# Input, value and output projections moved from fp32 to three-term float32r products, with the weights, transposed input and context split into high and low parts and the step slots rearranged

A Trainium2 kernel in raw Bass, reviewed for correctness before it was run.

## The reference

~~~python
import numpy as np
import jax
import jax.numpy as jnp
def _softmax(x, axis=-1):
    return jax.nn.softmax(x, axis=axis)
def _gelu(x):
    return jax.nn.gelu(x, approximate=True)
def _silu(x):
    return jax.nn.silu(x)
def _sigmoid(x):
    return jax.nn.sigmoid(x)
def _layernorm(x, axis=-1, eps=1e-05):
    m = jnp.mean(x, axis=axis, keepdims=True)
    v = jnp.var(x, axis=axis, keepdims=True)
    return (x - m) / jnp.sqrt(v + eps)
def _scatter_add(tgt, idx, src, axis=0):
    return tgt.at[idx].add(src)
def _segment_sum(src, seg, n):
    return jax.ops.segment_sum(src, seg, n)
kernel_name = 'mk_adj_resnorm_d1_adj_r2_4fe635'
def setup_inputs(seed: int=0):
    np.random.seed(seed)
    _w = jnp.asarray
    def _rec_inputs():
        import jax
        import jax.numpy as jnp
        _gk = jax.random.key(seed)
        x = 7.22e-05 + 1 * jax.random.normal(jax.random.fold_in(_gk, 1), (32, 256, 256), jnp.float32)
        _a = jax.random.bernoulli(jax.random.fold_in(_gk, 2), 0.0625, (32, 256, 256))
        _a = jnp.logical_or(_a, jnp.swapaxes(_a, -1, -2))
        _a = jnp.logical_or(_a, jnp.eye(256, dtype=bool))
        _af = _a.astype(jnp.float32)
        _af = _af * jax.random.uniform(jax.random.fold_in(_gk, 3), (32, 256, 256), jnp.float32, 0.05, 1)
        adj = _af
        return (x, adj)
    x, adj = _rec_inputs()
    def _L0_gnn_setup():
        import jax, jax.numpy as jnp
        import numpy as np
        EMBED_DIM = 256
        NUM_HEADS = 8
        HEAD_DIM = EMBED_DIM // NUM_HEADS
        SCALE = HEAD_DIM ** (-0.5)
        B, S = (16, 512)
        key = jax.random.key(seed)
        ks = jax.random.split(key, 12)
        init = lambda k, shape: jax.random.normal(k, shape, dtype=jnp.float32) * EMBED_DIM ** (-0.5)
        return {'x': jax.random.normal(ks[0], (B, S, EMBED_DIM), dtype=jnp.float32), 'adj_matrix': jax.random.uniform(ks[1], (B, S, S), dtype=jnp.float32), 'bond_matrix': jax.random.uniform(ks[2], (B, S, S), dtype=jnp.float32), 'Wq': init(ks[3], (EMBED_DIM, EMBED_DIM)), 'bq': jnp.zeros((EMBED_DIM,), jnp.float32), 'Wk': init(ks[4], (EMBED_DIM, EMBED_DIM)), 'bk': jnp.zeros((EMBED_DIM,), jnp.float32), 'Wv': init(ks[5], (EMBED_DIM, EMBED_DIM)), 'bv': jnp.zeros((EMBED_DIM,), jnp.float32), 'Wo': init(ks[6], (EMBED_DIM, EMBED_DIM)), 'bo': jnp.zeros((EMBED_DIM,), jnp.float32), 'seq_len': S}
    _L0_gnn_all = _L0_gnn_setup()
    _L0_gnn_in = {k: v for k, v in _L0_gnn_all.items() if k in ('Wq', 'bq', 'Wk', 'bk', 'Wv', 'bv', 'Wo', 'bo')}
    del _L0_gnn_all
    return {'x': x, 'adj': adj, 'L0_gnn_Wq': _L0_gnn_in['Wq'], 'L0_gnn_bq': _L0_gnn_in['bq'], 'L0_gnn_Wk': _L0_gnn_in['Wk'], 'L0_gnn_bk': _L0_gnn_in['bk'], 'L0_gnn_Wv': _L0_gnn_in['Wv'], 'L0_gnn_bv': _L0_gnn_in['bv'], 'L0_gnn_Wo': _L0_gnn_in['Wo'], 'L0_gnn_bo': _L0_gnn_in['bo']}
def reference(x, adj, L0_gnn_Wq, L0_gnn_bq, L0_gnn_Wk, L0_gnn_bk, L0_gnn_Wv, L0_gnn_bv, L0_gnn_Wo, L0_gnn_bo):
    import jax
    import jax.numpy as jnp
    def _L0_gnn_ref(x, adj_matrix, bond_matrix, Wq, bq, Wk, bk, Wv, bv, Wo, bo, seq_len):
        import jax, jax.numpy as jnp
        import numpy as np
        EMBED_DIM = 256
        NUM_HEADS = 8
        HEAD_DIM = EMBED_DIM // NUM_HEADS
        SCALE = HEAD_DIM ** (-0.5)
        B, S = (16, 512)
        b = x.shape[0]
        def proj(W, bias):
            y = jnp.einsum('bse,fe->bsf', x, W) + bias
            return y.reshape(b, seq_len, NUM_HEADS, HEAD_DIM).transpose(0, 2, 1, 3)
        q, k, v = (proj(Wq, bq), proj(Wk, bk), proj(Wv, bv))
        scores = jnp.einsum('bhqd,bhkd->bhqk', q, k) * SCALE
        mask = (adj_matrix + bond_matrix)[:, None, :, :]
        scores = scores * mask
        attn = jax.nn.softmax(scores, axis=-1)
        ctx = jnp.einsum('bhqk,bhkd->bhqd', attn, v)
        ctx = ctx.transpose(0, 2, 1, 3).reshape(b, seq_len, EMBED_DIM)
        return jnp.einsum('bse,fe->bsf', ctx, Wo) + bo
    x = _layernorm(x + _L0_gnn_ref(x, adj, adj, L0_gnn_Wq, L0_gnn_bq, L0_gnn_Wk, L0_gnn_bk, L0_gnn_Wv, L0_gnn_bv, L0_gnn_Wo, L0_gnn_bo, 256), axis=-1)
    return x
_drawn_inputs = setup_inputs
def setup_inputs(seed=0):
    import zlib
    import numpy as np
    out = dict(_drawn_inputs(seed))
    spreads = {'L0_gnn_bq': (0.0, 0.457),
     'L0_gnn_bk': (0.0, 0.57),
     'L0_gnn_bv': (0.0, 0.1),
     'L0_gnn_bo': (0.0, 0.1)}
    factors = {}
    for name, (base, spread) in spreads.items():
        noise = np.random.default_rng([zlib.crc32(name.encode()), seed]).standard_normal(out[name].shape)
        drawn = base * np.exp(spread * noise) if base else spread * noise
        out[name] = jnp.asarray(drawn.astype(out[name].dtype))
    for name, factor in factors.items():
        out[name] = (out[name] * factor).astype(out[name].dtype)
    return out
~~~

## The kernel before

This version passed the check below.

~~~python
from contextlib import ExitStack
import concourse.bass as bass
from concourse import mybir
from concourse.alu_op_type import AluOpType as ALU
ACT = mybir.ActivationFunctionType
F32 = mybir.dt.float32
F32R = mybir.dt.float32r
P = 128
B, S, E = 32, 256, 256
H, D = 8, 32
T = S // P
J = P // D
PAIRS = B // 2
LOW = 64
ROWS = LOW + H
EPS = 1e-5
LOWEST = -3.4028234e38
BODY = 4
FIRST = 3
LOOPS = 6
KQ_SLOTS = {1: 0, 2: 1, 4: 2, 5: 3}
V_SLOTS = {1: 0, 5: 1}
COLUMN_BANKS = 3
BANK_AGE = {0: 2, 1: 2, 2: 5}
def build(nc, x, x_t, adj, adj_t, wq, wk, wv, wo, bq, bk, bv, bo, out):
    ctx = ExitStack()
    with ctx:
        def sb(name, shape, dt=F32):
            return ctx.enter_context(nc.sbuf_tensor(name, shape, dt))
        def bank(name):
            return ctx.enter_context(nc.psum_tensor(name, [P, 512], F32))
        def sem(name):
            return ctx.enter_context(nc.semaphore(name))
        xt = sb("xt", [P, 2, T, 2, S])
        xr = sb("xr", [P, 2, 2, T, E])
        adj_rows = sb("adj_rows", [P, 2, 2, T, S])
        adj_cols = sb("adj_cols", [P, 2, 2, T, S])
        w_q, w_k, w_v, w_o = (sb(f"w_{n}", [P, T, E]) for n in "qkvo")
        b_q, b_k, b_v = (sb(f"b_{n}", [P, T]) for n in "qkv")
        b_o = sb("b_o", [1, E])
        bias = sb("bias", [P, E])
        whole = sb("whole", [P, 2, 512])
        parts = sb("parts", [P, 2, 4, T * 512], F32R)
        stack = sb("stack", [P, 2, 2, J, T * 512], F32R)
        v = sb("v", [P, 2, 2, T, E])
        top = sb("top", [P, 2, T, H])
        cut_top = sb("cut_top", [P, 2, T, ROWS], F32R)
        shift = sb("shift", [ROWS, S], F32R)
        pick = sb("pick", [ROWS, H, P], F32R)
        probs = sb("probs", [P, H, T * S])
        folded = sb("folded", [P, H, S])
        inverse = sb("inverse", [P, S])
        context = sb("context", [P, 2, S])
        y = sb("y", [P, T, E])
        stats = sb("stats", [P, T, 6])
        mean_var = sb("mean_var", [P, T, 2])
        scale = sb("scale", [P, 4, T])
        result = sb("result", [P, 2, T, E])
        ident = sb("ident", [P, P])
        ones = sb("ones", [P, P])
        draft = probs[0:ROWS, 0:2, :].rearrange("p a (b k) -> p (a b) k", k=P)
        row_bank = [bank(f"row_bank{n}") for n in range(2)]
        col_bank = [bank(f"col_bank{n}") for n in range(COLUMN_BANKS)]
        ctx_bank = bank("ctx_bank")
        proj_bank = bank("proj_bank")
        out_bank = bank("out_bank")
        weights_in = sem("weights_in")
        xt_in, x_in, adj_in, adj_t_in, stored = (
            [sem(f"{name}{n}") for n in range(2)] for name in ("xt_in", "x_in", "adj_in", "adj_t_in", "stored"))
        stacked = [[sem(f"stacked{n}_{j}") for j in range(J)] for n in range(2)]
        cleared, drafted, constants = sem("cleared"), sem("drafted"), sem("constants")
        picked = sem("picked")
        bias_made, bias_ready = sem("bias_made"), sem("bias_ready")
        kq_made, kq_high, kq_low = sem("kq_made"), sem("kq_high"), sem("kq_low")
        v_made, v_ready = sem("v_made"), sem("v_ready")
        rows_made, rows_used = sem("rows_made"), sem("rows_used")
        top_high, top_cut, top_turned, shift_ready = (
            sem("top_high"), sem("top_cut"), sem("top_turned"), sem("shift_ready"))
        cols_made, masked, shifted, probs_ready = (
            sem("cols_made"), sem("masked"), sem("shifted"), sem("probs_ready"))
        folded_ready = sem("folded_ready")
        ctx_made, logs_ready, inverted, ctx_ready = sem("ctx_made"), sem("logs_ready"), sem("inverted"), sem("ctx_ready")
        out_made, y_ready, stats_ready, mean_ready = (
            sem("out_made"), sem("y_ready"), sem("stats_ready"), sem("mean_ready"))
        var_added, sd_inverted, scale_ready = sem("var_added"), sem("sd_inverted"), sem("scale_ready")
        passed_dve, passed_pool = sem("passed_dve"), sem("passed_pool")
        x_ready, result_ready = sem("x_ready"), sem("result_ready")
        def flat(tile):
            return tile.rearrange("p a b c -> p (a b c)")
        out_d = out.rearrange("b (t p) e -> b p t e", p=P)
        def wait(eng, what, value):
            if not isinstance(value, int) or value > 0:
                eng.wait_ge(what, value)
        def head(pair, which, o, b):
            j, t = o // T, o % T
            return stack[:, pair % 2, which, j, t * 512 + b * S:t * 512 + (b + 1) * S]
        def stand_apart(eng, passed):
            eng.sem_inc(passed, 1)
        turn = []
        def run_steps(eng, step):
            for g in range(-3, FIRST):
                step(g, g)
            with eng.Fori(0, LOOPS) as u:
                turn.append(u)
                for k in range(FIRST, FIRST + BODY):
                    step(u * BODY + k, k)
            for g in range(FIRST + LOOPS * BODY, B + 2):
                step(g, g)
        def todo(g, k):
            loop = not isinstance(g, int)
            return {
                "rows": loop or 0 <= g + 1 < B,
                "cols": loop or 0 <= g < B,
                "before": loop or 0 <= g - 1 < B,
                "second": loop or 0 <= g - 2 < B,
                "kq": k % 2 == 1 and (loop or (g + 3) // 2 < PAIRS),
                "v": k % 2 == 0 and (loop or (g + 2) // 2 < PAIRS),
            }
        def half(g, k, add):
            return (g + add) // 2 if isinstance(g, int) else turn[-1] * (BODY // 2) + (k + add) // 2
        def nth(pair, kp):
            return pair // 2 if isinstance(pair, int) else turn[-1] + kp // 2
        block = ctx.enter_context(nc.Block())
        @block.sync
        def _(sp):
            for tile, dram in ((w_k, wk), (w_q, wq), (w_v, wv), (w_o, wo)):
                sp.dma_start(tile[:], dram).then_inc(weights_in, 16)
            for tile, dram in ((b_q, bq), (b_k, bk), (b_v, bv), (b_o, bo)):
                sp.dma_start(tile[:], dram).then_inc(weights_in, 16)
            sp.dma_start(flat(xt[:, 0]), x_t[0]).then_inc(xt_in[0], 16)
            def step(g, k):
                if not todo(g, k)["kq"]:
                    return
                pair, kp = half(g, k, 3), (k + 3) // 2
                if not isinstance(g, int) or g + 5 < 2 * PAIRS:
                    wait(sp, v_made, 2 * pair)
                    sp.dma_start(flat(xt[:, (kp + 1) % 2]), x_t[pair + 1]).then_inc(xt_in[(kp + 1) % 2], 16)
                for which in range(2):
                    wait(sp, kq_low, 4 * pair + 2 * which + 2)
                    for j in range(J):
                        wait(sp, cols_made, 8 * g + 2 * j + 2)
                        for group in range(J):
                            part = group % 2 if which == 0 else group // 2
                            sp.dma_start(stack[D * group:D * (group + 1), kp % 2, which, j, :].bitcast(F32),
                                         parts[D * j:D * (j + 1), kp % 2, 2 * which + part, :].bitcast(F32)
                                         ).then_inc(stacked[kp % 2][j], 16)
            run_steps(sp, step)
        @block.tensor
        def _(pe):
            def rows(n, kn, o):
                if o % T == 0:
                    pe.wait_ge(stacked[(kn // 2) % 2][o // T], nth(half(n, kn, -(kn % 2)), kn // 2) * (8 * 16) + 8 * 16)
                wait(pe, rows_used, 8 * n + o - 1)
                q, key = head(kn // 2, 1, o, kn % 2), head(kn // 2, 0, o, kn % 2)
                for t in range(T):
                    last = nc.tensor.matmul(row_bank[o % 2][:, t * S:(t + 1) * S], q[:, t * P:(t + 1) * P], key,
                                            start=(t == 0), stop=True, skip_group_check=True)
                last.then_inc(rows_made, 1)
            def cols(g, k, o):
                wait(pe, probs_ready, 8 * g + o - BANK_AGE.get(o, COLUMN_BANKS) + 1)
                q, key = head(k // 2, 1, o, k % 2), head(k // 2, 0, o, k % 2)
                for t in range(T):
                    last = nc.tensor.matmul(col_bank[o % COLUMN_BANKS][:, t * S:(t + 1) * S],
                                            key[:, t * P:(t + 1) * P], q,
                                            start=(t == 0), stop=True, skip_group_check=True)
                last.then_inc(cols_made, 1)
            def subtract_top(g, o):
                if o == 0:
                    pe.wait_ge(shift_ready, g + 1)
                pe.wait_ge(masked, 8 * g + o + 1)
                nc.tensor.matmul(col_bank[o % COLUMN_BANKS][:], pick[:, o, :],
                                 shift[:].unsqueeze(1).to_broadcast([ROWS, T, S]),
                                 start=False, stop=True, skip_group_check=True).then_inc(shifted, 1)
            def turn_top(g, k):
                pe.wait_ge(top_cut, g + 1)
                wait(pe, y_ready, g - 1)
                for t in range(T):
                    last = nc.tensor.transpose(out_bank[0:ROWS, t * P:(t + 1) * P],
                                               cut_top[:, k % 2, t, :].bitcast(F32), ident[:])
                last.then_inc(top_turned, 1)
            def project_kq(pair, kp, c):
                w = w_k if c < 2 else w_q
                if c == 0:
                    pe.wait_ge(xt_in[kp % 2], nth(pair, kp) * 16 + 16)
                    wait(pe, v_ready, 2 * pair)
                else:
                    pe.wait_ge(kq_high, 4 * pair + c)
                for t in range(T):
                    last = nc.tensor.matmul(proj_bank[:], w[:, t, (c % 2) * P:(c % 2 + 1) * P],
                                            xt[:, kp % 2, t].rearrange("p b s -> p (b s)"),
                                            start=(t == 0), stop=(t == T - 1))
                last.then_inc(kq_made, 1)
            def project_v(pair, kp, b):
                if b == 0:
                    pe.wait_ge(kq_high, 4 * pair + 4)
                else:
                    pe.wait_ge(v_ready, 2 * pair + 1)
                for n in range(T):
                    for t in range(T):
                        last = nc.tensor.matmul(proj_bank[:, n * E:(n + 1) * E],
                                                xt[:, kp % 2, t, b, n * P:(n + 1) * P], w_v[:, t, :],
                                                start=(n == 0 and t == 0), stop=(t == T - 1),
                                                skip_group_check=True)
                last.then_inc(v_made, 1)
            def weigh_v(g, k, half_):
                if half_ == 0:
                    pe.wait_ge(v_ready, g + 1)
                wait(pe, ctx_ready, 2 * g + half_)
                pe.wait_ge(folded_ready, 4 * g + 2 * half_ + 2)
                heads = range(J * half_, J * half_ + J)
                for t in range(T):
                    for o in heads:
                        c = D * (o % J)
                        nc.tensor.matmul(ctx_bank[c:c + D, 0:S], v[:, (k // 2) % 2, k % 2, t, o * D:(o + 1) * D],
                                         probs[:, o, t * S:(t + 1) * S], start=(t == 0), stop=(t == T - 1),
                                         tile_position=(0, c))
                for o in heads:
                    c = D * (o % J)
                    last = nc.tensor.matmul(ctx_bank[c:c + D, S:2 * S], ones[:, 0:D], folded[:, o, :],
                                            start=True, stop=True, tile_position=(0, c))
                last.then_inc(ctx_made, 1)
            def project_out(g):
                pe.wait_ge(ctx_ready, 2 * g + 2)
                if isinstance(g, int) and g + 1 == B:
                    pe.wait_ge(y_ready, g)
                else:
                    pe.wait_ge(shift_ready, g + 2)
                for n in range(T):
                    for f in range(T):
                        last = nc.tensor.matmul(out_bank[:, n * E:(n + 1) * E], context[:, f, n * P:(n + 1) * P],
                                                w_o[:, f, :], start=(n == 0 and f == 0), stop=(f == T - 1),
                                                skip_group_check=True)
                last.then_inc(out_made, 1)
            pe.wait_ge(constants, 1)
            pe.wait_ge(weights_in, 8 * 16)
            nc.tensor.matmul(out_bank[:, 0:E], ones[0:1, :], b_o[:], start=True, stop=False)
            for f in range(T):
                last = nc.tensor.matmul(out_bank[:, 0:E], b_v[:, f:f + 1].to_broadcast([P, P]), w_o[:, f, :],
                                        start=False, stop=(f == T - 1))
            last.then_inc(bias_made, 1)
            pe.wait_ge(bias_ready, 1)
            pe.wait_ge(picked, 1)
            def step(g, k):
                do = todo(g, k)
                for o in range(H):
                    if do["rows"]:
                        rows(g + 1, k + 1, o)
                    if do["cols"]:
                        cols(g, k, o)
                    if o == 0:
                        if do["before"]:
                            subtract_top(g - 1, H - 1)
                        if do["cols"]:
                            turn_top(g, k)
                    elif do["cols"]:
                        subtract_top(g, o - 1)
                    if do["kq"] and o in KQ_SLOTS:
                        project_kq(half(g, k, 3), (k + 3) // 2, KQ_SLOTS[o])
                    if do["v"] and o in V_SLOTS:
                        project_v(half(g, k, 2), (k + 2) // 2, V_SLOTS[o])
                    if o == 3 and do["before"]:
                        weigh_v(g - 1, k - 1, 1)
                    if o == 6 and do["before"]:
                        project_out(g - 1)
                    if o == 7 and do["cols"]:
                        weigh_v(g, k, 0)
            run_steps(pe, step)
        @block.vector
        def _(dve):
            def reduce_rows(n, kn, o):
                if o == 0:
                    dve.wait_ge(adj_in[(kn // 2) % 2], nth(half(n, kn, -(kn % 2)), kn // 2) * 16 + 16)
                dve.wait_ge(rows_made, 8 * n + o + 1)
                stand_apart(dve, passed_dve)
                for t in range(T):
                    tile = row_bank[o % 2][:, t * S:(t + 1) * S]
                    last = nc.vector.tensor_tensor_reduce(
                        tile, tile, adj_rows[:, (kn // 2) % 2, kn % 2, t, :], 1.0, LOWEST, ALU.mult, ALU.max,
                        top[:, kn % 2, t, o:o + 1])
                last.then_inc(rows_used, 1)
            def cut_tops(n, kn):
                dve.wait_ge(rows_used, 8 * n + 8)
                high, low = cut_top[:, kn % 2, :, 0:H], cut_top[:, kn % 2, :, LOW:ROWS]
                nc.vector.tensor_scalar(high, top[:, kn % 2], -1.0, None, ALU.mult).then_inc(top_high, 1)
                dve.wait_ge(top_high, n + 1)
                nc.vector.scalar_tensor_tensor(low, top[:, kn % 2], -1.0, high.bitcast(F32),
                                               ALU.mult, ALU.subtract).then_inc(top_cut, 1)
            def mask_cols(g, k, o):
                if o == 0:
                    dve.wait_ge(adj_t_in[(k // 2) % 2], nth(half(g, k, -(k % 2)), k // 2) * 16 + 16)
                dve.wait_ge(cols_made, 8 * g + o + 1)
                tile = col_bank[o % COLUMN_BANKS][:]
                nc.vector.tensor_tensor(tile, tile, adj_cols[:, (k // 2) % 2, k % 2].rearrange("p t s -> p (t s)"),
                                        ALU.mult).then_inc(masked, 1)
            def scale_context(g, half_):
                dve.wait_ge(inverted, 2 * g + half_ + 1)
                wait(dve, out_made, g)
                nc.vector.tensor_tensor(context[:, half_, :], ctx_bank[:, 0:S], inverse[:],
                                        ALU.mult).then_inc(ctx_ready, 1)
            def add_residual(g, k):
                dve.wait_ge(out_made, g + 1)
                dve.wait_ge(x_ready, g + 1)
                wait(dve, result_ready, g)
                nc.vector.tensor_tensor(y[:].rearrange("p t e -> p (t e)"), out_bank[:],
                                        xr[:, (k // 2) % 2, k % 2].rearrange("p t e -> p (t e)"),
                                        ALU.add).then_inc(y_ready, 1)
            def row_stats(g):
                dve.wait_ge(y_ready, g + 1)
                for t in range(T):
                    last = nc.vector.bn_stats(stats[:, t, :], y[:, t, :])
                last.then_inc(stats_ready, 1)
            def aggregate(g):
                dve.wait_ge(stats_ready, g + 1)
                wait(dve, scale_ready, g)
                stand_apart(dve, passed_dve)
                for t in range(T):
                    last = nc.vector.bn_aggr(mean_var[:, t, :], stats[:, t, :])
                last.then_inc(mean_ready, 1)
            nc.vector.memset(cut_top[:].bitcast(F32), 0.0)
            nc.vector.memset(scale[:, 1, :], -0.5)
            nc.vector.memset(ones[:], 1.0).then_inc(cleared, 1)
            dve.wait_ge(cleared, 1)
            dve.wait_ge(drafted, 3)
            nc.vector.tensor_copy(pick[:], draft).then_inc(picked, 1)
            dve.wait_ge(bias_made, 1)
            nc.vector.tensor_copy(bias[:], out_bank[:, 0:E]).then_inc(bias_ready, 1)
            def step(g, k):
                do = todo(g, k)
                for o in range(H):
                    if do["rows"]:
                        reduce_rows(g + 1, k + 1, o)
                        if o == H - 1:
                            cut_tops(g + 1, k + 1)
                    if do["cols"]:
                        mask_cols(g, k, o)
                    if do["before"]:
                        if o == 1:
                            scale_context(g - 1, 0)
                        if o == 5:
                            scale_context(g - 1, 1)
                        if o == 7:
                            add_residual(g - 1, k - 1)
                    if do["second"]:
                        if o == 0:
                            row_stats(g - 2)
                        if o == 1:
                            aggregate(g - 2)
            run_steps(dve, step)
        @block.scalar
        def _(act):
            def load_masks(pair, kp):
                wait(act, masked, 16 * (pair - 1))
                act.dma_start(flat(adj_rows[:, kp % 2]), adj[pair]).then_inc(adj_in[kp % 2], 16)
                act.dma_start(flat(adj_cols[:, kp % 2]), adj_t[pair]).then_inc(adj_t_in[kp % 2], 16)
            def load_x(pair, kp):
                wait(act, y_ready, 2 * (pair - 1))
                act.dma_start(flat(xr[:, kp % 2]), x[pair]).then_inc(x_in[kp % 2], 16)
            def exp(g, k, o):
                act.wait_ge(shifted, 8 * g + o + 1)
                if o % J == 0:
                    wait(act, ctx_made, 2 * g - 1 + o // J)
                nc.scalar.activation(probs[:, o, :], col_bank[o % COLUMN_BANKS][:], ACT.Exp,
                                     scale=2.0 * float(D) ** -0.5).then_inc(probs_ready, 1)
            def invert(g, half_):
                act.wait_ge(ctx_made, 2 * g + half_ + 1)
                wait(act, ctx_ready, 2 * g + half_)
                nc.scalar.activation(inverse[:], ctx_bank[:, S:2 * S], ACT.Ln).then_inc(logs_ready, 1)
                act.wait_ge(logs_ready, 2 * g + half_ + 1)
                nc.scalar.activation(inverse[:], inverse[:], ACT.Exp, scale=-1.0).then_inc(inverted, 1)
            def copy_shift(g):
                act.wait_ge(top_turned, g + 1)
                nc.scalar.copy(shift[:], out_bank[0:ROWS, 0:S]).then_inc(shift_ready, 1)
            def cut_kq(pair, kp, c):
                act.wait_ge(kq_made, 4 * pair + c + 1)
                wait(act, kq_low, 4 * pair + c - 1)
                b = (b_k if c < 2 else b_q)[:, c % 2:c % 2 + 1]
                nc.scalar.activation(whole[:, c % 2, :], proj_bank[:], ACT.Identity, bias=b)
                nc.scalar.activation(parts[:, kp % 2, 2 * (c // 2), (c % 2) * 512:(c % 2 + 1) * 512],
                                     proj_bank[:], ACT.Identity, bias=b).then_inc(kq_high, 1)
            def copy_v(pair, kp, b):
                act.wait_ge(v_made, 2 * pair + b + 1)
                nc.scalar.copy(v[:, kp % 2, b].rearrange("p t e -> p (t e)"), proj_bank[:]).then_inc(v_ready, 1)
            def normalise(g, k):
                act.wait_ge(scale_ready, g + 1)
                act.wait_ge(stored[k % 2], half(g, k, -(k % 2)) * 16 + 16)
                for t in range(T):
                    last = nc.scalar.activation(result[:, k % 2, t, :], y[:, t, :], ACT.Identity,
                                                bias=scale[:, 3, t:t + 1], scale=scale[:, 2, t:t + 1])
                last.then_inc(result_ready, 1)
            def store(g, k):
                act.wait_ge(result_ready, g + 1)
                act.dma_start(out_d[g], result[:, k % 2]).then_inc(stored[k % 2], 16)
            for n in range(2):
                act.sem_inc(stored[n], 16)
            nc.scalar.preload_act_table_set("natural_log_exp_and_others")
            act.wait_ge(weights_in, 8 * 16)
            act.wait_ge(picked, 1)
            def step(g, k):
                do = todo(g, k)
                for o in range(H):
                    if o == 0:
                        if do["before"]:
                            exp(g - 1, k - 1, H - 1)
                        if do["cols"]:
                            copy_shift(g)
                        if do["v"]:
                            load_masks(half(g, k, 2), (k + 2) // 2)
                        if k % 2 == 1 and do["rows"]:
                            load_x(half(g, k, 1), (k + 1) // 2)
                    elif do["cols"]:
                        exp(g, k, o - 1)
                    if do["kq"] and o in KQ_SLOTS:
                        cut_kq(half(g, k, 3), (k + 3) // 2, KQ_SLOTS[o])
                    if do["v"] and o in V_SLOTS:
                        copy_v(half(g, k, 2), (k + 2) // 2, V_SLOTS[o])
                    if do["before"] and o in (0, 4):
                        invert(g - 1, o // 4)
                    if do["second"]:
                        if o == 4:
                            normalise(g - 2, k - 2)
                        if o == 5:
                            store(g - 2, k - 2)
            run_steps(act, step)
            for n in range(2):
                act.wait_ge(stored[n], 16 * (B // 2) + 16)
        @block.gpsimd
        def _(pool):
            def low_kq(pair, kp, c):
                pool.wait_ge(kq_high, 4 * pair + c + 1)
                cut = slice((c % 2) * 512, (c % 2 + 1) * 512)
                nc.gpsimd.tensor_tensor(parts[:, kp % 2, 2 * (c // 2) + 1, cut], whole[:, c % 2, :],
                                        parts[:, kp % 2, 2 * (c // 2), cut].bitcast(F32),
                                        ALU.subtract).then_inc(kq_low, 1)
            def fold(g, i):
                pool.wait_ge(probs_ready, 8 * g + 2 * i + 2)
                wait(pool, ctx_made, 2 * g - 1 + i // 2)
                nc.gpsimd.tensor_tensor(folded[:, 2 * i:2 * i + 2, :], probs[:, 2 * i:2 * i + 2, 0:S],
                                        probs[:, 2 * i:2 * i + 2, S:2 * S], ALU.add).then_inc(folded_ready, 1)
            def add_bias(pair, kp, b):
                if b == 0:
                    pool.wait_ge(x_in[kp % 2], nth(pair, kp) * 16 + 16)
                tile = xr[:, kp % 2, b]
                nc.gpsimd.tensor_tensor(tile, tile, bias[:].unsqueeze(1).to_broadcast([P, T, E]),
                                        ALU.add).then_inc(x_ready, 1)
            def make_scale(g):
                pool.wait_ge(mean_ready, g + 1)
                wait(pool, result_ready, g)
                stand_apart(pool, passed_pool)
                nc.gpsimd.tensor_scalar(scale[:, 0, :], mean_var[:, :, 1], EPS, 1.0, ALU.add,
                                        ALU.mult).then_inc(var_added, 1)
                pool.wait_ge(var_added, g + 1)
                nc.gpsimd.tensor_tensor(scale[:, 2, :], scale[:, 0, :], scale[:, 1, :],
                                        ALU.pow).then_inc(sd_inverted, 1)
                pool.wait_ge(sd_inverted, 2 * g + 1)
                nc.gpsimd.tensor_tensor(scale[:, 3, :], mean_var[:, :, 0], scale[:, 2, :],
                                        ALU.mult).then_inc(sd_inverted, 1)
                pool.wait_ge(sd_inverted, 2 * g + 2)
                stand_apart(pool, passed_pool)
                nc.gpsimd.tensor_scalar(scale[:, 3, :], scale[:, 3, :], -1.0, 0.0, ALU.mult,
                                        ALU.add).then_inc(scale_ready, 1)
            nc.gpsimd.memset(ident[:], 0.0)
            nc.gpsimd.memset(draft, 0.0).then_inc(drafted, 1)
            pool.wait_ge(drafted, 1)
            nc.gpsimd.affine_select(out=ident[:], in_=ident[:], compare_op=ALU.not_equal, fill=1.0, base=0,
                                    pattern=[[-1, P]], channel_multiplier=1)
            nc.gpsimd.affine_select(out=draft, in_=draft, compare_op=ALU.not_equal, fill=1.0, base=0,
                                    pattern=[[-1, H], [0, P]], channel_multiplier=1).then_inc(drafted, 1)
            pool.wait_ge(drafted, 2)
            nc.gpsimd.affine_select(out=draft, in_=draft, compare_op=ALU.not_equal, fill=1.0, base=-LOW,
                                    pattern=[[-1, H], [0, P]], channel_multiplier=1).then_inc(drafted, 1)
            pool.wait_ge(cleared, 1)
            pool.wait_ge(drafted, 3)
            pool.memset(folded[:, 0, 0:1], 0.0).then_inc(constants, 1)
            pool.wait_ge(bias_ready, 1)
            def step(g, k):
                do = todo(g, k)
                for o in range(H):
                    if do["before"] and o == 1:
                        fold(g - 1, 3)
                    if do["cols"] and o in (3, 5, 7):
                        fold(g, (o - 3) // 2)
                    if do["kq"] and o in KQ_SLOTS:
                        low_kq(half(g, k, 3), (k + 3) // 2, KQ_SLOTS[o])
                    if do["second"] and o == 2:
                        make_scale(g - 2)
                    if do["cols"] and k % 2 == 0 and o in (4, 6):
                        add_bias(half(g, k, 0), k // 2, (o - 4) // 2)
            run_steps(pool, step)
def kernel(x, adj, L0_gnn_Wq, L0_gnn_bq, L0_gnn_Wk, L0_gnn_bk, L0_gnn_Wv, L0_gnn_bv, L0_gnn_Wo, L0_gnn_bo):
    import numpy as np
    import concourse.bacc as bacc
    from concourse.bass_utils import run_bass_kernel_spmd
    def rows_in(w):
        return np.ascontiguousarray(w.transpose().reshape(T, P, -1).transpose(1, 0, 2))
    def by_tile(w):
        return w.reshape(J, T, D, -1).transpose(1, 0, 2, 3).reshape(w.shape)
    def pairs(a, order):
        a = a.reshape(PAIRS, 2, T, P, -1).transpose((0, 3, 1, 2, 4) if order == "b t" else (0, 3, 2, 1, 4))
        return np.ascontiguousarray(a.reshape(PAIRS, P, -1))
    x, adj = np.asarray(x), np.asarray(adj)
    wq, wk, wv, wo = (np.asarray(w) for w in (L0_gnn_Wq, L0_gnn_Wk, L0_gnn_Wv, L0_gnn_Wo))
    bq, bk, bv, bo = (np.asarray(b) for b in (L0_gnn_bq, L0_gnn_bk, L0_gnn_bv, L0_gnn_bo))
    data = {
        "x": pairs(x, "b t"),
        "x_t": pairs(x.transpose(0, 2, 1), "t b"),
        "adj": pairs(adj, "b t"),
        "adj_t": pairs(adj.transpose(0, 2, 1), "b t"),
        "wq": rows_in(by_tile(wq)),
        "wk": rows_in(by_tile(wk)),
        "wv": rows_in(wv),
        "wo": rows_in(wo),
        "bq": np.ascontiguousarray(by_tile(bq).reshape(T, P).transpose()),
        "bk": np.ascontiguousarray(by_tile(bk).reshape(T, P).transpose()),
        "bv": np.ascontiguousarray(bv.reshape(T, P).transpose()),
        "bo": bo.reshape(1, E),
    }
    nc = bacc.Bacc("TRN2", target_bir_lowering=False, num_devices=1)
    args = [nc.dram_tensor(f"in_{n}", a.shape, F32, kind="ExternalInput").ap() for n, a in data.items()]
    out = nc.dram_tensor("out", (B, S, E), F32, kind="ExternalOutput").ap()
    build(nc, *args, out)
    r = run_bass_kernel_spmd(nc, [{f"in_{n}": a for n, a in data.items()}], core_ids=[0])
    return r.results[0]["out"]
~~~

## The change

The change replaces the fp32 matmuls of the Q, K, V and output projections with float32r matmuls. Each operand is split into a rounded high part and a remainder, and the products high·high, high·low and low·high are summed in PSUM. Weights are staged in the not yet used upper half of `probs` and cut once by the Vector engine. Each pair's transposed input is cut one step ahead by the Scalar engine and GpSimd, and the context is cut the same way before the output projection. Slots inside a step move so that the tensor engine does this work while it waits for masked columns.

~~~diff
--- before.py
+++ after.py
@@ -17,10 +17,12 @@
 LOWEST = -3.4028234e38
 BODY = 4
 FIRST = 3
 LOOPS = 6
-KQ_SLOTS = {1: 0, 2: 1, 4: 2, 5: 3}
-V_SLOTS = {1: 0, 5: 1}
+KQ_SLOTS = {1: 0, 3: 1, 4: 2, 5: 3}
+V_SLOTS = {1: 0, 3: 1}
+X_SLOTS = {4: 0, 5: 1}
+TERMS = [(a, b, t) for a, b in ((0, 0), (0, 1), (1, 0)) for t in range(T)]
 COLUMN_BANKS = 3
 BANK_AGE = {0: 2, 1: 2, 2: 5}
 def build(nc, x, x_t, adj, adj_t, wq, wk, wv, wo, bq, bk, bv, bo, out):
     ctx = ExitStack()
@@ -30,13 +32,14 @@
         def bank(name):
             return ctx.enter_context(nc.psum_tensor(name, [P, 512], F32))
         def sem(name):
             return ctx.enter_context(nc.semaphore(name))
-        xt = sb("xt", [P, 2, T, 2, S])
+        xt = sb("xt", [P, T, 2 * S])
+        xt_parts = sb("xt_parts", [P, 2, T, 2 * S], F32R)
         xr = sb("xr", [P, 2, 2, T, E])
         adj_rows = sb("adj_rows", [P, 2, 2, T, S])
         adj_cols = sb("adj_cols", [P, 2, 2, T, S])
-        w_q, w_k, w_v, w_o = (sb(f"w_{n}", [P, T, E]) for n in "qkvo")
+        w_parts = sb("w_parts", [P, 2, 4, T, E], F32R)
         b_q, b_k, b_v = (sb(f"b_{n}", [P, T]) for n in "qkv")
         b_o = sb("b_o", [1, E])
         bias = sb("bias", [P, E])
         whole = sb("whole", [P, 2, 512])
@@ -50,24 +53,28 @@
         probs = sb("probs", [P, H, T * S])
         folded = sb("folded", [P, H, S])
         inverse = sb("inverse", [P, S])
         context = sb("context", [P, 2, S])
+        ctx_parts = sb("ctx_parts", [P, 2, 2, S], F32R)
         y = sb("y", [P, T, E])
         stats = sb("stats", [P, T, 6])
         mean_var = sb("mean_var", [P, T, 2])
         scale = sb("scale", [P, 4, T])
         result = sb("result", [P, 2, T, E])
         ident = sb("ident", [P, P])
         ones = sb("ones", [P, P])
+        w_whole = probs[:, 4:8, :].rearrange("p w (t e) -> p w t e", t=T)
         draft = probs[0:ROWS, 0:2, :].rearrange("p a (b k) -> p (a b) k", k=P)
         row_bank = [bank(f"row_bank{n}") for n in range(2)]
         col_bank = [bank(f"col_bank{n}") for n in range(COLUMN_BANKS)]
         ctx_bank = bank("ctx_bank")
         proj_bank = bank("proj_bank")
         out_bank = bank("out_bank")
         weights_in = sem("weights_in")
-        xt_in, x_in, adj_in, adj_t_in, stored = (
-            [sem(f"{name}{n}") for n in range(2)] for name in ("xt_in", "x_in", "adj_in", "adj_t_in", "stored"))
+        x_in, adj_in, adj_t_in, stored = (
+            [sem(f"{name}{n}") for n in range(2)] for name in ("x_in", "adj_in", "adj_t_in", "stored"))
+        xt_in, xt_high, xt_low = sem("xt_in"), sem("xt_high"), sem("xt_low")
+        w_high, w_cut = sem("w_high"), sem("w_cut")
         stacked = [[sem(f"stacked{n}_{j}") for j in range(J)] for n in range(2)]
         cleared, drafted, constants = sem("cleared"), sem("drafted"), sem("constants")
         picked = sem("picked")
         bias_made, bias_ready = sem("bias_made"), sem("bias_ready")
@@ -79,8 +86,9 @@
         cols_made, masked, shifted, probs_ready = (
             sem("cols_made"), sem("masked"), sem("shifted"), sem("probs_ready"))
         folded_ready = sem("folded_ready")
         ctx_made, logs_ready, inverted, ctx_ready = sem("ctx_made"), sem("logs_ready"), sem("inverted"), sem("ctx_ready")
+        ctx_high, ctx_low = sem("ctx_high"), sem("ctx_low")
         out_made, y_ready, stats_ready, mean_ready = (
             sem("out_made"), sem("y_ready"), sem("stats_ready"), sem("mean_ready"))
         var_added, sd_inverted, scale_ready = sem("var_added"), sem("sd_inverted"), sem("scale_ready")
         passed_dve, passed_pool = sem("passed_dve"), sem("passed_pool")
@@ -97,9 +105,9 @@
         def stand_apart(eng, passed):
             eng.sem_inc(passed, 1)
         turn = []
         def run_steps(eng, step):
-            for g in range(-3, FIRST):
+            for g in range(-4, FIRST):
                 step(g, g)
             with eng.Fori(0, LOOPS) as u:
                 turn.append(u)
                 for k in range(FIRST, FIRST + BODY):
@@ -113,29 +121,30 @@
                 "cols": loop or 0 <= g < B,
                 "before": loop or 0 <= g - 1 < B,
                 "second": loop or 0 <= g - 2 < B,
                 "kq": k % 2 == 1 and (loop or (g + 3) // 2 < PAIRS),
-                "v": k % 2 == 0 and (loop or (g + 2) // 2 < PAIRS),
+                "x": k % 2 == 0 and (loop or (g + 4) // 2 < PAIRS),
+                "v": k % 2 == 0 and (loop or 0 <= (g + 2) // 2 < PAIRS),
             }
         def half(g, k, add):
             return (g + add) // 2 if isinstance(g, int) else turn[-1] * (BODY // 2) + (k + add) // 2
         def nth(pair, kp):
             return pair // 2 if isinstance(pair, int) else turn[-1] + kp // 2
         block = ctx.enter_context(nc.Block())
         @block.sync
         def _(sp):
-            for tile, dram in ((w_k, wk), (w_q, wq), (w_v, wv), (w_o, wo)):
-                sp.dma_start(tile[:], dram).then_inc(weights_in, 16)
+            for n, dram in enumerate((wk, wq, wv, wo)):
+                sp.dma_start(w_whole[:, n], dram).then_inc(weights_in, 16)
             for tile, dram in ((b_q, bq), (b_k, bk), (b_v, bv), (b_o, bo)):
                 sp.dma_start(tile[:], dram).then_inc(weights_in, 16)
-            sp.dma_start(flat(xt[:, 0]), x_t[0]).then_inc(xt_in[0], 16)
+            sp.dma_start(xt[:].rearrange("p t s -> p (t s)"), x_t[0]).then_inc(xt_in, 16)
             def step(g, k):
                 if not todo(g, k)["kq"]:
                     return
                 pair, kp = half(g, k, 3), (k + 3) // 2
                 if not isinstance(g, int) or g + 5 < 2 * PAIRS:
-                    wait(sp, v_made, 2 * pair)
-                    sp.dma_start(flat(xt[:, (kp + 1) % 2]), x_t[pair + 1]).then_inc(xt_in[(kp + 1) % 2], 16)
+                    wait(sp, xt_low, 2 * pair + 2)
+                    sp.dma_start(xt[:].rearrange("p t s -> p (t s)"), x_t[pair + 1]).then_inc(xt_in, 16)
                 for which in range(2):
                     wait(sp, kq_low, 4 * pair + 2 * which + 2)
                     for j in range(J):
                         wait(sp, cols_made, 8 * g + 2 * j + 2)
@@ -178,30 +187,30 @@
                     last = nc.tensor.transpose(out_bank[0:ROWS, t * P:(t + 1) * P],
                                                cut_top[:, k % 2, t, :].bitcast(F32), ident[:])
                 last.then_inc(top_turned, 1)
             def project_kq(pair, kp, c):
-                w = w_k if c < 2 else w_q
                 if c == 0:
-                    pe.wait_ge(xt_in[kp % 2], nth(pair, kp) * 16 + 16)
+                    pe.wait_ge(xt_low, 2 * pair + 2)
                     wait(pe, v_ready, 2 * pair)
                 else:
                     pe.wait_ge(kq_high, 4 * pair + c)
-                for t in range(T):
-                    last = nc.tensor.matmul(proj_bank[:], w[:, t, (c % 2) * P:(c % 2 + 1) * P],
-                                            xt[:, kp % 2, t].rearrange("p b s -> p (b s)"),
-                                            start=(t == 0), stop=(t == T - 1))
+                features = slice((c % 2) * P, (c % 2 + 1) * P)
+                for n, (a, b, t) in enumerate(TERMS):
+                    last = nc.tensor.matmul(proj_bank[:], w_parts[:, a, c // 2, t, features],
+                                            xt_parts[:, b, t, :],
+                                            start=(n == 0), stop=(n == len(TERMS) - 1))
                 last.then_inc(kq_made, 1)
             def project_v(pair, kp, b):
                 if b == 0:
                     pe.wait_ge(kq_high, 4 * pair + 4)
                 else:
                     pe.wait_ge(v_ready, 2 * pair + 1)
                 for n in range(T):
-                    for t in range(T):
-                        last = nc.tensor.matmul(proj_bank[:, n * E:(n + 1) * E],
-                                                xt[:, kp % 2, t, b, n * P:(n + 1) * P], w_v[:, t, :],
-                                                start=(n == 0 and t == 0), stop=(t == T - 1),
-                                                skip_group_check=True)
+                    nodes = slice(b * S + n * P, b * S + (n + 1) * P)
+                    for i, (a, c, t) in enumerate(TERMS):
+                        last = nc.tensor.matmul(proj_bank[:, n * E:(n + 1) * E], xt_parts[:, a, t, nodes],
+                                                w_parts[:, c, 2, t, :], start=(n == 0 and i == 0),
+                                                stop=(i == len(TERMS) - 1), skip_group_check=True)
                 last.then_inc(v_made, 1)
             def weigh_v(g, k, half_):
                 if half_ == 0:
                     pe.wait_ge(v_ready, g + 1)
@@ -219,52 +228,54 @@
                     last = nc.tensor.matmul(ctx_bank[c:c + D, S:2 * S], ones[:, 0:D], folded[:, o, :],
                                             start=True, stop=True, tile_position=(0, c))
                 last.then_inc(ctx_made, 1)
             def project_out(g):
-                pe.wait_ge(ctx_ready, 2 * g + 2)
+                pe.wait_ge(ctx_low, 2 * g + 2)
                 if isinstance(g, int) and g + 1 == B:
                     pe.wait_ge(y_ready, g)
                 else:
                     pe.wait_ge(shift_ready, g + 2)
                 for n in range(T):
-                    for f in range(T):
-                        last = nc.tensor.matmul(out_bank[:, n * E:(n + 1) * E], context[:, f, n * P:(n + 1) * P],
-                                                w_o[:, f, :], start=(n == 0 and f == 0), stop=(f == T - 1),
-                                                skip_group_check=True)
+                    nodes = slice(n * P, (n + 1) * P)
+                    for i, (a, b, f) in enumerate(TERMS):
+                        last = nc.tensor.matmul(out_bank[:, n * E:(n + 1) * E], ctx_parts[:, a, f, nodes],
+                                                w_parts[:, b, 3, f, :], start=(n == 0 and i == 0),
+                                                stop=(i == len(TERMS) - 1), skip_group_check=True)
                 last.then_inc(out_made, 1)
             pe.wait_ge(constants, 1)
             pe.wait_ge(weights_in, 8 * 16)
             nc.tensor.matmul(out_bank[:, 0:E], ones[0:1, :], b_o[:], start=True, stop=False)
             for f in range(T):
-                last = nc.tensor.matmul(out_bank[:, 0:E], b_v[:, f:f + 1].to_broadcast([P, P]), w_o[:, f, :],
+                last = nc.tensor.matmul(out_bank[:, 0:E], b_v[:, f:f + 1].to_broadcast([P, P]), w_whole[:, 3, f, :],
                                         start=False, stop=(f == T - 1))
             last.then_inc(bias_made, 1)
             pe.wait_ge(bias_ready, 1)
             pe.wait_ge(picked, 1)
+            pe.wait_ge(w_cut, 1)
             def step(g, k):
                 do = todo(g, k)
                 for o in range(H):
                     if do["rows"]:
                         rows(g + 1, k + 1, o)
                     if do["cols"]:
                         cols(g, k, o)
+                    if do["kq"] and o in KQ_SLOTS:
+                        project_kq(half(g, k, 3), (k + 3) // 2, KQ_SLOTS[o])
+                    if do["v"] and o in V_SLOTS:
+                        project_v(half(g, k, 2), (k + 2) // 2, V_SLOTS[o])
+                    if o == 2 and do["before"]:
+                        weigh_v(g - 1, k - 1, 1)
+                    if o == 6 and do["before"]:
+                        project_out(g - 1)
+                    if o == 7 and do["cols"]:
+                        weigh_v(g, k, 0)
                     if o == 0:
                         if do["before"]:
                             subtract_top(g - 1, H - 1)
                         if do["cols"]:
                             turn_top(g, k)
                     elif do["cols"]:
                         subtract_top(g, o - 1)
-                    if do["kq"] and o in KQ_SLOTS:
-                        project_kq(half(g, k, 3), (k + 3) // 2, KQ_SLOTS[o])
-                    if do["v"] and o in V_SLOTS:
-                        project_v(half(g, k, 2), (k + 2) // 2, V_SLOTS[o])
-                    if o == 3 and do["before"]:
-                        weigh_v(g - 1, k - 1, 1)
-                    if o == 6 and do["before"]:
-                        project_out(g - 1)
-                    if o == 7 and do["cols"]:
-                        weigh_v(g, k, 0)
             run_steps(pe, step)
         @block.vector
         def _(dve):
             def reduce_rows(n, kn, o):
@@ -293,9 +304,9 @@
                 nc.vector.tensor_tensor(tile, tile, adj_cols[:, (k // 2) % 2, k % 2].rearrange("p t s -> p (t s)"),
                                         ALU.mult).then_inc(masked, 1)
             def scale_context(g, half_):
                 dve.wait_ge(inverted, 2 * g + half_ + 1)
-                wait(dve, out_made, g)
+                wait(dve, ctx_low, 2 * g + half_ - 1)
                 nc.vector.tensor_tensor(context[:, half_, :], ctx_bank[:, 0:S], inverse[:],
                                         ALU.mult).then_inc(ctx_ready, 1)
             def add_residual(g, k):
                 dve.wait_ge(out_made, g + 1)
@@ -321,8 +332,15 @@
             nc.vector.memset(ones[:], 1.0).then_inc(cleared, 1)
             dve.wait_ge(cleared, 1)
             dve.wait_ge(drafted, 3)
             nc.vector.tensor_copy(pick[:], draft).then_inc(picked, 1)
+            dve.wait_ge(weights_in, 8 * 16)
+            high = w_parts[:, 0].rearrange("p w t e -> p (w t e)")
+            whole_w = probs[:, 4:8, :].rearrange("p w e -> p (w e)")
+            nc.vector.tensor_copy(high, whole_w).then_inc(w_high, 1)
+            dve.wait_ge(w_high, 1)
+            nc.vector.tensor_tensor(w_parts[:, 1].rearrange("p w t e -> p (w t e)"), whole_w, high.bitcast(F32),
+                                    ALU.subtract).then_inc(w_cut, 1)
             dve.wait_ge(bias_made, 1)
             nc.vector.tensor_copy(bias[:], out_bank[:, 0:E]).then_inc(bias_ready, 1)
             def step(g, k):
                 do = todo(g, k)
@@ -335,9 +353,9 @@
                         mask_cols(g, k, o)
                     if do["before"]:
                         if o == 1:
                             scale_context(g - 1, 0)
-                        if o == 5:
+                        if o == 4:
                             scale_context(g - 1, 1)
                         if o == 7:
                             add_residual(g - 1, k - 1)
                     if do["second"]:
@@ -366,8 +384,17 @@
                 wait(act, ctx_ready, 2 * g + half_)
                 nc.scalar.activation(inverse[:], ctx_bank[:, S:2 * S], ACT.Ln).then_inc(logs_ready, 1)
                 act.wait_ge(logs_ready, 2 * g + half_ + 1)
                 nc.scalar.activation(inverse[:], inverse[:], ACT.Exp, scale=-1.0).then_inc(inverted, 1)
+            def cut_context(g, half_):
+                act.wait_ge(ctx_ready, 2 * g + half_ + 1)
+                wait(act, out_made, g)
+                nc.scalar.copy(ctx_parts[:, 0, half_, :], context[:, half_, :]).then_inc(ctx_high, 1)
+            def cut_x(pair, t):
+                if t == 0:
+                    act.wait_ge(xt_in, 16 * pair + 16)
+                    wait(act, v_made, 2 * pair)
+                nc.scalar.copy(xt_parts[:, 0, t, :], xt[:, t, :]).then_inc(xt_high, 1)
             def copy_shift(g):
                 act.wait_ge(top_turned, g + 1)
                 nc.scalar.copy(shift[:], out_bank[0:ROWS, 0:S]).then_inc(shift_ready, 1)
             def cut_kq(pair, kp, c):
@@ -394,8 +421,9 @@
                 act.sem_inc(stored[n], 16)
             nc.scalar.preload_act_table_set("natural_log_exp_and_others")
             act.wait_ge(weights_in, 8 * 16)
             act.wait_ge(picked, 1)
+            act.wait_ge(w_cut, 1)
             def step(g, k):
                 do = todo(g, k)
                 for o in range(H):
                     if o == 0:
@@ -412,10 +440,14 @@
                     if do["kq"] and o in KQ_SLOTS:
                         cut_kq(half(g, k, 3), (k + 3) // 2, KQ_SLOTS[o])
                     if do["v"] and o in V_SLOTS:
                         copy_v(half(g, k, 2), (k + 2) // 2, V_SLOTS[o])
-                    if do["before"] and o in (0, 4):
-                        invert(g - 1, o // 4)
+                    if do["x"] and o in X_SLOTS:
+                        cut_x(half(g, k, 4), X_SLOTS[o])
+                    if do["before"] and o in (0, 3):
+                        invert(g - 1, o // 3)
+                    if do["before"] and o in (1, 4):
+                        cut_context(g - 1, o // 4)
                     if do["second"]:
                         if o == 4:
                             normalise(g - 2, k - 2)
                         if o == 5:
@@ -430,8 +462,16 @@
                 cut = slice((c % 2) * 512, (c % 2 + 1) * 512)
                 nc.gpsimd.tensor_tensor(parts[:, kp % 2, 2 * (c // 2) + 1, cut], whole[:, c % 2, :],
                                         parts[:, kp % 2, 2 * (c // 2), cut].bitcast(F32),
                                         ALU.subtract).then_inc(kq_low, 1)
+            def low_x(pair, t):
+                pool.wait_ge(xt_high, 2 * pair + t + 1)
+                nc.gpsimd.tensor_tensor(xt_parts[:, 1, t, :], xt[:, t, :], xt_parts[:, 0, t, :].bitcast(F32),
+                                        ALU.subtract).then_inc(xt_low, 1)
+            def low_context(g, half_):
+                pool.wait_ge(ctx_high, 2 * g + half_ + 1)
+                nc.gpsimd.tensor_tensor(ctx_parts[:, 1, half_, :], context[:, half_, :],
+                                        ctx_parts[:, 0, half_, :].bitcast(F32), ALU.subtract).then_inc(ctx_low, 1)
             def fold(g, i):
                 pool.wait_ge(probs_ready, 8 * g + 2 * i + 2)
                 wait(pool, ctx_made, 2 * g - 1 + i // 2)
                 nc.gpsimd.tensor_tensor(folded[:, 2 * i:2 * i + 2, :], probs[:, 2 * i:2 * i + 2, 0:S],
@@ -474,10 +514,14 @@
             pool.wait_ge(bias_ready, 1)
             def step(g, k):
                 do = todo(g, k)
                 for o in range(H):
-                    if do["before"] and o == 1:
+                    if do["before"] and o == 0:
                         fold(g - 1, 3)
+                    if do["x"] and o in X_SLOTS:
+                        low_x(half(g, k, 4), X_SLOTS[o])
+                    if do["before"] and o in (1, 4):
+                        low_context(g - 1, o // 4)
                     if do["cols"] and o in (3, 5, 7):
                         fold(g, (o - 3) // 2)
                     if do["kq"] and o in KQ_SLOTS:
                         low_kq(half(g, k, 3), (k + 3) // 2, KQ_SLOTS[o])
~~~

## The check

The check is the build for the chip, then a run in the instruction-level simulator with its race detector on. The run must end, and the outputs must be finite and agree with the reference within bounds. The ways it can end:

A. it passes
B. a data race: two accesses to the same memory (SBUF, PSUM or DRAM) that nothing orders, a PSUM bank conflict among them
C. a semaphore race: a wait that different increments can meet, or an increment or clear that is not ordered with a wait and can change what the wait sees
D. deadlock or hang: instructions wait on each other for ever, whether the build finds the cycle, the simulator stops, or the run times out
E. NaN or inf turns up in an output or on the way
F. wrong values: finite, but they differ from the reference by more than the check allows
G. a read of memory that was never written or still holds another tile's data, or an access out of bounds
H. the build refuses the kernel: no space, an operand or instruction that the hardware rules do not allow, or a check of the builder such as low-precision accumulation
I. the chip stops the program with an error

## The review, before the run

**SBUF space.** The tiles sum to about 211,400 bytes per partition: `stack` 65,536, `parts` 32,768, `w_parts` and `probs` 16,384 each, `xt_parts` 8,192, `ctx_parts` 4,096, `xt` now 4,096, and the rest. The Trainium skill's SBUF page gives 224 KiB less 16 KiB of descriptor scratch, which is 212,992 bytes. It fits with roughly 1.5 KiB spare. Semaphores number about 61.

**Weights staged in `probs[:, 4:8]`.**
- `draft` uses heads 0 and 1 only, so the two are disjoint.
- The DMAs are awaited at the full `8 * 16`.
- The DVE orders its own read after write with `dve.wait_ge(w_high, 1)`.
- The first overwriter is `exp(0, 4)`. ACT has passed `act.wait_ge(w_cut, 1)`, which covers the DVE reads.
- The bias matmul's read is covered because `exp` waits on `shifted`, which PE raises after `bias_ready`.
- PE waits on `w_cut` before any projection.

**`xt`, now a single buffer.** SP reloads it after `wait(sp, xt_low, 2 * pair + 2)`. That covers both GpSimd reads and, through `xt_high`, both ACT reads. Only one load is in flight, so `16 * pair + 16` on the single `xt_in` can be met by one history only. Loads cover pairs 0 to 15: g=25 loads 15, and g=27 fails `g + 5 < 2 * PAIRS`.

**`xt_parts`, single.** `cut_x(pair)` runs at g=2·pair−4 and waits for `v_made` ≥ 2·pair. That is the second `project_v(pair-1)`, issued at slot 3 of the same step, while the cut is at slots 4 and 5. `low_x` inherits the order through `xt_high`. `project_kq` waits for `xt_low` ≥ 2·pair+2.

**Trip bounds.** g=−4 does only `x` for pair 0, because `v` now has a lower bound. In the loop, `x` reaches g=26, pair 15. At g=28 it stops and `v` does pair 15.

**Context.**
- `scale_context(g, h)` waits for `ctx_low` ≥ 2g+h−1, which is exactly `low_context(g-1, h)`. It therefore follows both readers of `context`, and dropping the `out_made` wait there is sound.
- `cut_context` carries `wait(act, out_made, g)`, protecting `ctx_parts` from the preceding `project_out`.
- `project_out` waits for `ctx_low` ≥ 2g+2, meaning both halves.

**`v` reuse.** At g=2·pair−2, `copy_v(pair, 1)` overwrites the batch read by `weigh_v(g-1, …, 1)`. That read is now at slot 2, and `project_v` b=1 is at slot 3, so `v_made` follows it in PE order.

**Deadlock, steady step g.**
- PE slot 2 `weigh_v(g-1, 1)` needs `ctx_ready` 2g−1 (DVE slot 1, fed by ACT slot 0) and `folded_ready` 4g. `fold(g-1, 3)` moved to Pool slot 0 and needs `exp(g-1, 7)` from ACT slot 0. None of these needs `subtract_top(g, 1)`, which now comes later.
- PE slot 6 `project_out` needs Pool slot 4, ACT slot 4 and DVE slot 4, which need PE only through slot 4.
- PE slot 7 `weigh_v(g, 0)` needs `fold(g, 1)`. Pool first does `low_x` t=1, fed by ACT slot 5 after `exp(g, 4)`, which needs `subtract_top(g, 4)` from PE slot 5.
- K/Q slots 3, 4 and 5 each need ACT's cut from the preceding K/Q slot.
- ACT and Pool agree on order at slot 4 (x, then context). At slot 1 the order differs but no cycle closes, because `cut_kq` c=0 needs only an earlier pair's `kq_low`.

**PSUM.** `project_v` and `project_out` set `start` only on the first matmul in the bank. The Trainium skill's PSUM page says this clears the bits of the whole bank, so the second column half overwrites and then accumulates. `out_bank` passes between `turn_top`, `copy_shift`, `project_out` and `add_residual` under the unchanged `y_ready` and `shift_ready` waits. `shift` is safe because `subtract_top(g-1, 7)` still precedes `turn_top(g)`.

**Indices.** `w_parts` slots 0 to 3 are k, q, v, o, matching `c // 2`, 2 and 3. `xt` is (t, b·S+s), matching `nodes`. The loop names in `TERMS` do not shadow `b` in `project_v` or `c` in `project_kq`.

**Numerics.** Only low·low is dropped, which is negligible if the copies round to float32r. `tensor_copy` and `scalar.copy` must round as `activation` already does. If they did not, the loss would be float32r-sized.

**Least trusted:** the SBUF margin, then rounding in the plain copies.

A 0.86, B 0.04, C 0.01, D 0.03, E 0.01, F 0.02, G 0.01, H 0.02, I 0.00

Forecast: A

## The result

The version passed the check.

## Which parts matter

Each of these was run through the same check:

- the change without its part at lines 370 to 480 (from `def copy_shift(g):`) of the kernel before: deadlocked ("DeadlockException: Deadlock detected! / simulate(): machine quiescent with 56 timeline(s) still parked — deadlock: /   core 0 I-2338: parked on SemWait { wait: SyncWait { sync_type: semaphore, id: 103, ant_name: Some("adj_in0"), wait_mode: sem_ge_imm, wait_value: Some(16), wait_reg: None }, receive_overhead_ns: 11 }")

## Why

The change adds two chains, for the transposed input and for the context. Each runs from a writer through the ACT cut and the GpSimd remainder to PE, and its counts meet its waits exactly.

**The run with a part left out.** Lines 370 to 480 hold `cut_context`, `cut_x`, `low_x`, `low_context` and their calls, and besides them ACT's wait on `w_cut` and the slot moves of `invert` and `fold`. Without `cut_x` and `low_x` nothing increments `xt_low`.
- In code order, PE's first projection (g=−3, slot 1) stands at `pe.wait_ge(xt_low, 2 * pair + 2)`, needing 2.
- ACT, in the same trip, stands in `cut_kq` at `kq_made` ≥ 1. Its `load_masks` for pair 0 comes only in trip g=−2.
- DVE's first trip with rows is g=−1. It waits there for `adj_in[0]` ≥ 16, which that load would raise.

The tool printed that last wait: `adj_in0`, 16. The chain behind it is read from the code. The run and this chain show that the producers of `xt_low` are indispensable; they do not test the context producers or the finer orderings below.

**`xt`, one buffer.** The reload follows `wait(sp, xt_low, 2 * pair + 2)`. That count stands after both remainders, each of which follows its ACT copy through `xt_high`. Waiting on `xt_high` instead could have left GpSimd reading during the reload (not run).

**`xt_parts`, one buffer.** `wait(act, v_made, 2 * pair)` holds the cut until the previous pair's last value projection. At even g, `cut_x` takes pair (g+4)/2 and waits for g+4. `project_v` of pair (g+2)/2 with b=1, at slot 3, raises exactly g+4. The cut stands at slots 4 and 5. At slot 0 it would have deadlocked: that projection waits for `copy_v` at ACT slot 1, behind the cut (not run).

**`context` and `ctx_parts`.** `wait(dve, ctx_low, 2 * g + half_ - 1)` equals the count after `low_context(g-1, half_)`, the last reader. `wait(act, out_made, g)` protects `ctx_parts` from the preceding `project_out`, and `pe.wait_ge(ctx_low, 2 * g + 2)` asks for both halves.

**`v`.** The second value projection moved from slot 5 to slot 3, and `weigh_v(g - 1, k - 1, 1)` moved from 3 to 2. `copy_v` with b=1 overwrites the batch that this `weigh_v` reads, and PE order stands between them: the projection that raises `v_made` follows `weigh_v`. A second order exists: before this copy ACT does `exp(g, 2)`, which waits for PE's `subtract_top(g, 2)` at the end of slot 3. Had `weigh_v` stayed at slot 3, behind the projection in the code, `v_made` would no longer have covered it, but that second order still would (not run).

**The extra trip.** Steps now begin at g=−4. The new lower bound in `0 <= (g + 2) // 2 < PAIRS` excludes pair −1. Without it g=−4 would also have called `project_v`, `copy_v` and `load_masks` for pair −1, with waits for `v_ready` ≥ −1 and `v_made` ≥ −1 and a load from `adj[-1]` (not run).

**Staged weights.** They lie in heads 4 to 7 of `probs`, beside `draft` in heads 0 and 1. PE and ACT both wait on `w_cut` before their steps, so `exp` cannot overwrite them first.

**Space.** The tiles sum to about 211,300 bytes per partition. By the Trainium skill's SBUF page about 212,992 are usable. A second `xt` buffer (4,096 more) or separate staging (8,192 more) would exceed that figure (not run).

**Numbers.** `TERMS` keeps all products but low·low, and `start` is set only on the first matmul of the bank. The pass settles that the result is within bounds. It does not show how much the low terms contribute, or how the plain copies round to float32r.

## On a chip

The pass leaves open how closely a float32r product, and a plain copy into a float32r tile, behave on the chip as in the simulator. Nothing shown describes that rounding, so this doubt rests on nothing shown.

## The review in hindsight

The forecast was right. What decided it was pairing each new buffer with its last reader by count: "`scale_context(g, h)` waits for `ctx_low` ≥ 2g+h−1, which is exactly `low_context(g-1, h)`", and likewise `v_made` for `xt_parts`. Noting that `weigh_v` now precedes the moved `project_v` gave a sound order for the reuse of `v`, although ACT's wait in `exp(g, 2)` orders it as well.

One gap is real. "ACT and Pool agree on order at slot 4 (x, then context)" describes even trips only. In odd trips ACT does `cut_kq` c=2 before `cut_context`, while Pool does `low_context` before `low_kq`. This closes because c=2 waits only for `kq_low` ≥ 4·pair+1, raised by Pool's slot 1, and for `kq_made`, whose PE matmul waits on ACT's slot 3. The review made this argument for slot 1 and not here; the conclusion stands.

Its doubt about rounding in the plain copies was fairly placed, and the pass settles it only as far as the bounds go.

## What to carry to other kernels

When a double buffer becomes a single one, name its last reader and check that the next writer's wait equals the count after that reader, on every engine that reads it. When slots move, look for hazards held only by one engine's program order and confirm that reader and later producer still stand in that order. When a new intermediate stage is added, confirm that every new semaphore that is waited on has its producer in the code: in the run with the producers left out, the one wait shown was on `adj_in0`, a semaphore whose wait and increment lines the change had not touched.
